# Reordered and unrolled PE work in the edge-count phase, the output projection and the attention numerators, with the key feature map spread over DVE units

A Trainium2 kernel in raw Bass, reviewed for correctness before it was run.

## The reference

~~~python
import numpy as np
import jax
import jax.numpy as jnp
def _softmax(x, axis=-1):
    return jax.nn.softmax(x, axis=axis)
def _gelu(x):
    return jax.nn.gelu(x, approximate=True)
def _silu(x):
    return jax.nn.silu(x)
def _sigmoid(x):
    return jax.nn.sigmoid(x)
def _layernorm(x, axis=-1, eps=1e-05):
    m = jnp.mean(x, axis=axis, keepdims=True)
    v = jnp.var(x, axis=axis, keepdims=True)
    return (x - m) / jnp.sqrt(v + eps)
def _scatter_add(tgt, idx, src, axis=0):
    return tgt.at[idx].add(src)
def _segment_sum(src, seg, n):
    return jax.ops.segment_sum(src, seg, n)
kernel_name = 'mk_gps_d1_gnn_r32_6d92fe'
def setup_inputs(seed: int=0):
    np.random.seed(seed)
    _w = jnp.asarray
    def _rec_inputs():
        import jax
        import jax.numpy as jnp
        _gk = jax.random.key(seed)
        x = -0.0003019 + 1 * jax.random.normal(jax.random.fold_in(_gk, 1), (625, 1024), jnp.float32)
        src = jax.random.randint(jax.random.fold_in(_gk, 2), (10000,), 0, 625, jnp.int32)
        dst = jax.random.randint(jax.random.fold_in(_gk, 3), (10000,), 0, 625, jnp.int32)
        _o = jnp.argsort(dst, stable=True)
        src = src[_o]
        dst = dst[_o]
        return (x, src, dst)
    x, src, dst = _rec_inputs()
    def _L0_gnn_setup():
        import jax, jax.numpy as jnp
        import numpy as np
        N, IN_FEAT, OUT_FEAT, HEADS, E = (625, 1024, 256, 4, 10000)
        NEG_SLOPE = 0.2
        key = jax.random.key(seed)
        k1, k2, k3, k4, k5, k6 = jax.random.split(key, 6)
        h = jax.random.normal(k1, (N, IN_FEAT), dtype=jnp.float32)
        src = jax.random.randint(k2, (E,), 0, N, dtype=jnp.int32)
        dst = jax.random.randint(k3, (E,), 0, N, dtype=jnp.int32)
        W = jax.random.normal(k4, (HEADS, IN_FEAT, OUT_FEAT), dtype=jnp.float32) * (1.0 / np.sqrt(IN_FEAT))
        a_l = jax.random.normal(k5, (HEADS, OUT_FEAT), dtype=jnp.float32) * (1.0 / np.sqrt(OUT_FEAT))
        a_r = jax.random.normal(k6, (HEADS, OUT_FEAT), dtype=jnp.float32) * (1.0 / np.sqrt(OUT_FEAT))
        return {'h': h, 'W': W, 'a_l': a_l, 'a_r': a_r, 'src': src, 'dst': dst}
    _L0_gnn_all = _L0_gnn_setup()
    _L0_gnn_in = {k: v for k, v in _L0_gnn_all.items() if k in ('W', 'a_l', 'a_r')}
    del _L0_gnn_all
    def _L0_mix_setup():
        import jax, jax.numpy as jnp
        import numpy as np
        B, S, D_MODEL, N_HEADS = (4, 256, 1024, 16)
        D_K = D_MODEL // N_HEADS
        key = jax.random.key(seed)
        k1, k2, k3 = jax.random.split(key, 3)
        x = jax.random.normal(k1, (B, S, D_MODEL), dtype=jnp.float32)
        w_qkv = jax.random.normal(k2, (D_MODEL, 3 * D_MODEL), dtype=jnp.float32) * (1.0 / np.sqrt(D_MODEL))
        w_o = jax.random.normal(k3, (D_MODEL, D_MODEL), dtype=jnp.float32) * (1.0 / np.sqrt(D_MODEL))
        return {'x': x, 'w_qkv': w_qkv, 'w_o': w_o}
    _L0_mix_all = _L0_mix_setup()
    _L0_mix_in = {k: v for k, v in _L0_mix_all.items() if k in ('w_qkv', 'w_o')}
    del _L0_mix_all
    def _L0_ffn_setup():
        import jax, jax.numpy as jnp
        import numpy as np
        IN_FEATURES = 1024
        OUT_FEATURES = 1024
        B, S = (8, 128)
        key = jax.random.key(seed)
        kx, kw = jax.random.split(key)
        x = jax.random.normal(kx, (B, S, IN_FEATURES), dtype=jnp.float32)
        weight = jax.random.normal(kw, (OUT_FEATURES, IN_FEATURES), dtype=jnp.float32) * 0.1
        bias = jnp.zeros((OUT_FEATURES,), dtype=jnp.float32)
        return {'x': x, 'weight': weight, 'bias': bias}
    _L0_ffn_all = _L0_ffn_setup()
    _L0_ffn_in = {k: v for k, v in _L0_ffn_all.items() if k in ('weight', 'bias')}
    del _L0_ffn_all
    return {'x': x, 'src': src, 'dst': dst, 'L0_gnn_W': _L0_gnn_in['W'], 'L0_gnn_a_l': _L0_gnn_in['a_l'], 'L0_gnn_a_r': _L0_gnn_in['a_r'], 'L0_mix_w_qkv': _L0_mix_in['w_qkv'], 'L0_mix_w_o': _L0_mix_in['w_o'], 'L0_ffn_weight': _L0_ffn_in['weight'], 'L0_ffn_bias': _L0_ffn_in['bias']}
def reference(x, src, dst, L0_gnn_W, L0_gnn_a_l, L0_gnn_a_r, L0_mix_w_qkv, L0_mix_w_o, L0_ffn_weight, L0_ffn_bias):
    import jax
    import jax.numpy as jnp
    def _L0_gnn_ref(h, W, a_l, a_r, src, dst):
        import jax, jax.numpy as jnp
        import numpy as np
        N, IN_FEAT, OUT_FEAT, HEADS, E = (625, 1024, 256, 4, 10000)
        NEG_SLOPE = 0.2
        z = jnp.einsum('ni,hif->nhf', h, W)
        el = jnp.einsum('nhf,hf->nh', z, a_l)
        er = jnp.einsum('nhf,hf->nh', z, a_r)
        e = jax.nn.leaky_relu(el[src] + er[dst], NEG_SLOPE)
        m = jax.ops.segment_max(e, dst, num_segments=N)
        ex = jnp.exp(e - m[dst])
        s = jax.ops.segment_sum(ex, dst, num_segments=N)
        alpha = ex / s[dst]
        out = jax.ops.segment_sum(alpha[:, :, None] * z[src], dst, num_segments=N)
        return out.reshape(N, HEADS * OUT_FEAT)
    def _L0_mix_ref(x, w_qkv, w_o):
        import jax, jax.numpy as jnp
        import numpy as np
        B, S, D_MODEL, N_HEADS = (4, 256, 1024, 16)
        D_K = D_MODEL // N_HEADS
        b, s, dm = x.shape
        h, d = (N_HEADS, D_K)
        qkv = (x @ w_qkv).reshape(b, s, 3, h, d)
        q, k, v = (qkv[:, :, 0], qkv[:, :, 1], qkv[:, :, 2])
        q = jax.nn.elu(q) + 1.0
        k = jax.nn.elu(k) + 1.0
        kv = jnp.einsum('bnhd,bnhf->bhdf', k, v)
        k_sum = k.sum(axis=1)
        numerator = jnp.einsum('bnhd,bhdf->bnhf', q, kv)
        denominator = jnp.einsum('bnhd,bhd->bnh', q, k_sum)[..., None] + 1e-06
        attn = (numerator / denominator).reshape(b, s, dm)
        return attn @ w_o
    def _L0_ffn_ref(x, weight, bias):
        import jax, jax.numpy as jnp
        import numpy as np
        IN_FEATURES = 1024
        OUT_FEATURES = 1024
        B, S = (8, 128)
        w_scale = jnp.mean(jnp.abs(weight))
        q_weight = jnp.sign(weight) * (jnp.abs(weight) > 0.5 * w_scale).astype(weight.dtype)
        i_scale = jnp.max(jnp.abs(x)) / 127.0
        q_input = jnp.clip(jnp.round(x / i_scale), -128.0, 127.0)
        out = jnp.einsum('bsk,ok->bso', q_input, q_weight) * w_scale * i_scale
        out = out + bias
        return out
    xn = _layernorm(x, axis=-1)
    x = x + _L0_gnn_ref(xn, L0_gnn_W, L0_gnn_a_l, L0_gnn_a_r, src, dst) + _L0_mix_ref(xn[None], L0_mix_w_qkv, L0_mix_w_o)[0]
    x = x + _L0_ffn_ref(_layernorm(x, axis=-1)[None], L0_ffn_weight, L0_ffn_bias)[0]
    return x
_drawn_inputs = setup_inputs
def setup_inputs(seed=0):
    import zlib
    import numpy as np
    out = dict(_drawn_inputs(seed))
    spreads = {'L0_ffn_bias': (0.0, 0.1)}
    factors = {}
    for name, (base, spread) in spreads.items():
        noise = np.random.default_rng([zlib.crc32(name.encode()), seed]).standard_normal(out[name].shape)
        drawn = base * np.exp(spread * noise) if base else spread * noise
        out[name] = jnp.asarray(drawn.astype(out[name].dtype))
    for name, factor in factors.items():
        out[name] = (out[name] * factor).astype(out[name].dtype)
    return out
~~~

## The kernel before

This version passed the check below.

Parts that the change does not touch are left out, as marked.

~~~python
import concourse.bass as bass
from concourse import mybir
from contextlib import ExitStack
def gps_layer(nc, x, edges, a_lr, weights, ffn_weights, bias, out):
    f32, f32r, bf16 = mybir.dt.float32, mybir.dt.float32r, mybir.dt.bfloat16
    f16, i16, i32, fp8 = mybir.dt.float16, mybir.dt.int16, mybir.dt.int32, mybir.dt.float8e4
    ALU, ACT = mybir.AluOpType, mybir.ActivationFunctionType
    AX = mybir.AxisListType
    ds = bass.ds
    N, D = x.shape
    P = 125
    NT = N // P
    KT = D // 128
    HEADS, F = 4, 256
    CH = 512
    DK, PAIR = 64, 128
    NPAIR = D // PAIR
    HP = NPAIR // 2
    E = edges.shape[1]
    ET = E // P
    SEG = ET // NT
    RING = SEG // 2
    STATS_AT = [0, 1, 2, 3, 5, 6, 6, 7]
    QUAD = 4
    HALF = (N + 1) // 2 + 1
    NPAD = 2 * ((N + 1) // 2)
    BASE = 4096
    GROUP_SEGS = [(0, 1), (2, 3), (4,)]
    NG = len(GROUP_SEGS)
    assert max(len(g) for g in GROUP_SEGS) * SEG * P < BASE and NT * P == N and ET * P == E
    MAGIC = 12582912.0
    NEG = -1.0e38
    NEG_FLOOR = -4.0e37
    SLOPE, LN_EPS, DEN_EPS = 0.2, 1e-5, 1e-6
    Z_CH, KV_CH = 2, 4
    N1 = N // 2 // 2 * 2
    HALVES = [(slice(0, N1), slice(0, N1)), (slice(N1 - N % 2, N), slice(N1, N))]
    RQ = (Z_CH + KV_CH) * KT
    UPS = 2 * NT
    NU = D // CH * KT
    ctx = ExitStack()
    with ctx:
        base = (nc.sbuf_base + 31) // 32 * 32
        AREA = 60480
        RAW, WHI, WLO = 126016, 134208, 142400
        KVO, CNT, MSK, ELB, GAT = 150592, 154752, 161024, 167296, 172320
        PHI, TERN, TMP, FRAW, IOTA, END = 174752, 184992, 193184, 203424, 207520, 208800
        ctx.enter_context(nc.sbuf_tensor("arena", [128, END], mybir.dt.uint8))
        def at(name, shape, dtype, offset):
            return nc.alloc_sbuf_tensor_at(name, shape, dtype, offset=base + offset)
        def sb(name, shape, dtype=f32):
            return ctx.enter_context(nc.sbuf_tensor(name, shape, dtype))
# ... lines 53 to 113 left out
        ps = ctx.enter_context(nc.psum_tensor("ps", [128, 8, 512], f32))
        pt_ps = ps[:, 5:8, :].rearrange("p b (c q) -> p (b c) q", q=128)
        AGG = 7
        def sem(name):
            return ctx.enter_context(nc.semaphore(name))
# ... lines 119 to 151 left out
        num_done, at_den, at_rec, attn_ready = sem("num_done"), sem("at_den"), sem("at_rec"), sem("attn_ready")
        attn_t, attn_hi, attn_lo = sem("attn_t"), sem("attn_hi"), sem("attn_lo")
        wo_done, x1, centred_in = sem("wo_done"), sem("x1"), sem("centred_in")
        ln_b, ln_p = sem("ln_b"), sem("ln_p")
        gm, gm_ps = sem("gm"), sem("gm_ps")
        quant, quant_ps, quant_ready = sem("quant"), sem("quant_ps"), sem("quant_ready")
        biased, ffn_done, y_ready, stored = sem("biased"), sem("ffn_done"), sem("y_ready"), sem("stored")
        LNB = 10
        PARTS = [(0, CH), (CH, D)]
        LAST_PARTS = [(0, CH), (CH, CH + CH // 2), (CH + CH // 2, D)]
        LNS = 9
        ELS = 4
        TERN_FIRST = 6
        NUNIT = HEADS * NT
        UNIT_STEPS = [5, 6, 7, 9, 10, 11, 12, 13, 14, 15]
        EL_STEP = 2
        def unit(u):
            return u // NT, u % NT
        def stream_q(i):
            return RQ + i if i < QUAD else RQ + QUAD + 2 * (i - QUAD) + 1
        def stream_o(i):
            return RQ + QUAD + 2 * i if i < NU - QUAD else RQ + NU + i
        NSTREAM = RQ + 2 * NU
        EARLY = RQ + QUAD
        PB = [3, 3, 2]
        def wo_bank(t, i):
            return 2 * (t % 2) + i
        block = ctx.enter_context(nc.Block())
        @block.sync
        def _(sp):
            sp.dma_start(edge_i[:], edges.rearrange("a (p t) -> p a t", p=P)).then_inc(edges_in, 16)
# ... lines 183 to 199 left out
            QA = EARLY // QUAD + 1
# ... lines 201 to 224 left out
        def _(pool):
            pool.iota(iota[:], [[1, NPAD]], base=0, channel_multiplier=0,
                      allow_small_or_imprecise_dtypes=True).then_inc(consts, 1)
            pool.memset(zeros[:], 0.0).then_inc(consts, 1)
            pool.memset(ones[:], 1.0).then_inc(consts, 1)
            pool.memset(ident[:], 0.0).then_inc(consts, 1)
# ... lines 231 to 263 left out
            for t in range(NT):
                pool.wait_ge(centred_in, t + 1)
                pool.tensor_tensor(x_sb[:, t, :], x_sb[:, t, :], bias_sb[:], ALU.add).then_inc(biased, 1)
        @block.scalar
        def _(act):
# ... lines 269 to 288 left out
            def copy_counts(g):
                for nt in range(NT):
                    act.wait_ge(count_done, g * NT + nt + 1)
                    act.activation(packed[:, g, nt, :], ps[:P, nt, :HALF], ACT.Copy).then_inc(bank_free, 1)
            def abs_of(pair):
                for u in (2 * pair, 2 * pair + 1):
# ... lines 295 to 313 left out
            copy_counts(2)
            def step_split(ci, k, q):
                s = k % QUAD
                act.wait_ge(raw_in[s], q * 16 + 16)
                if k < KT - 1:
                    act.wait_ge(w_used, ci * (KT - 1) + (k + 1))
                else:
                    act.wait_ge(proj_done, ci * NT + NT)
                hi_unit(s)
            with act.Fori(0, Z_CH) as c:
                for k in range(KT - 1):
                    step_split(c, k, c * 2 + (k // QUAD + 1))
                for nt in range(NT):
                    act.wait_ge(proj_done, c * NT + (nt + 1))
                    act.wait_ge(z_used, c * NT + (nt + 1))
                    act.activation(tmp[:, nt, :], ps[:P, nt, :], ACT.Copy).then_inc(bank_free, 1)
                step_split(c, KT - 1, c * 2 + 2)
                for nt in range(NT):
                    act.wait_ge(bank_free, (c + NG) * NT + (nt + 1))
                    act.activation(z_hi[:, nt, ds(c * CH, CH)], tmp[:, nt, :], ACT.Copy).then_inc(z_hi_ready, 1)
            def phi(dst, ci, round_, between):
                def exp(nt):
                    act.wait_ge(k_min, round_ * NT + (nt + 1))
                    act.activation(dst[:, nt, :], dst[:, nt, :], ACT.Exp).then_inc(k_exp, 1)
                for nt in range(NT):
                    act.wait_ge(proj_done, ci * NT + (nt + 1))
                    act.wait_ge(k_ready, round_ * NT + (nt + 1))
                    act.activation(tmp[:, nt, :], ps[:P, nt, :], ACT.Copy).then_inc(bank_free, 1)
                between()
                for nt in range(NT):
# ... lines 344 to 350 left out
            with act.Fori(0, 2) as j:
                for g in range(2 * KT):
# ... lines 353 to 370 left out
                    elif g == 2 * KT - 1:
                        for nt in range(NT):
# ... lines 373 to 375 left out
                            act.activation(v_sb[:, nt, :, 0:PAIR],
                                           ps[:P, nt, :].rearrange("p (r f) -> p r f", f=PAIR),
                                           ACT.Copy).then_inc(bank_free, 1)
                        split()
                    else:
                        split()
            def hi_at(dst, pos):
                act.wait_ge(raw_in[pos % QUAD], 16 * (pos // QUAD + 1))
                act.activation(dst, w_raw[:, pos % QUAD, :], ACT.Copy).then_inc(w_hi_ready, 1)
            def hi_q(i):
                if i + QUAD < NU:
                    if i % 2 == 0:
                        act.wait_ge(w_used, (Z_CH + KV_CH) * (KT - 1) + i // 2 + 1)
                    else:
                        act.wait_ge(q_done, i + 1)
# ... lines 391 to 428 left out
        def _(dve):
            def rstd_step(i, c, signal, n):
# ... lines 431 to 437 left out
                elif i == 2:
                    dve.tensor_scalar(c[:, 4:5], c[:, 3:4], -0.5, 1.5, ALU.mult, ALU.add).then_inc(signal, 1)
                else:
                    dve.tensor_tensor(c[:, 6:7], c[:, 4:5], c[:, 2:3], ALU.mult).then_inc(signal, 1)
            dve.wait_ge(edges_in, 16)
            dve.tensor_copy(dst_f[:], edge_i[:, 1, :]).then_inc(idx, 1)
            dve.tensor_scalar(half_i[:, 0, :], edge_i[:, 0, :], 1, None, ALU.arith_shift_right).then_inc(idx, 1)
            dve.tensor_scalar(half_i[:, 1, :], edge_i[:, 0, :], 1, None, ALU.bitwise_and).then_inc(idx, 1)
            dve.wait_ge(idx, 3)
            dve.tensor_copy(src_half[:], half_i[:, 0, :]).then_inc(idx, 1)
            dve.tensor_scalar(src_worth[:], half_i[:, 1, :], float(BASE - 1), 1.0, ALU.mult, ALU.add).then_inc(idx, 1)
            dve.wait_ge(idx, 5)
            dve.wait_ge(consts, 5)
            def onehots(n, s):
                dve.wait_ge(oh_used, n * SEG + (s + 1))
                dve.tensor_scalar(onehot_dst[:, s % RING, :], iota[:], dst_f[:, ds(n * SEG + s, 1)], None,
                                  ALU.is_equal).then_inc(oh_ready, 1)
                dve.tensor_scalar(onehot_src[:, s % RING, :], iota[:, :HALF], src_half[:, ds(n * SEG + s, 1)],
                                  src_worth[:, ds(n * SEG + s, 1)], ALU.is_equal, ALU.mult).then_inc(oh_ready, 1)
            def statistics(n, step):
                row = x_sb[:, ds(n, 1), :].rearrange("p a d -> p (a d)")
# ... lines 459 to 466 left out
                elif step == 3:
                    dve.wait_ge(ln_a, n * LNS + 3)
                    dve.tensor_scalar(c[:, 0:1], mv[:, 1:2], LN_EPS, None, ALU.add).then_inc(ln_a, 1)
                    dve.tensor_scalar(c[:, 7:8], mv[:, 0:1], -1.0, None, ALU.mult).then_inc(ln_a, 1)
                else:
                    if step == 4:
# ... lines 473 to 490 left out
            ups = 0
            dve.wait_ge(bank_free, NG * NT)
            for g in range(NG):
                pk, un, cs = packed[:, g, :, :], unpack[:], csum[:]
                dve.tensor_scalar(un, pk, -BASE / 2.0 + 48.0, 1.0 / BASE, ALU.add, ALU.mult).then_inc(up, 1)
                ups += 1
                dve.wait_ge(up, ups)
                dve.tensor_scalar(un, un, MAGIC, MAGIC, ALU.add, ALU.subtract).then_inc(up, 1)
                ups += 1
                dve.wait_ge(up, ups)
                dve.scalar_tensor_tensor(pk, un, -float(BASE), pk, ALU.mult, ALU.add).then_inc(up, 1)
                if g == 0:
                    dve.tensor_copy(cs, un).then_inc(up, 1)
                elif g < NG - 1:
                    dve.tensor_tensor(cs, cs, un, ALU.add).then_inc(up, 1)
                else:
                    dve.tensor_tensor(counts[:, :, 1:NPAD:2], cs[:, :, :NPAD // 2], un[:, :, :NPAD // 2],
                                      ALU.add).then_inc(up, 1)
                ups += 2
                dve.wait_ge(up, ups)
            for g in range(1, NG - 1):
                dve.tensor_tensor(packed[:, 0, :, :], packed[:, 0, :, :], packed[:, g, :, :], ALU.add).then_inc(up, 1)
                ups += 1
                dve.wait_ge(up, ups)
            dve.tensor_tensor(counts[:, :, 0:NPAD:2], packed[:, 0, :, :NPAD // 2],
                              packed[:, NG - 1, :, :NPAD // 2], ALU.add).then_inc(up, 1)
            ups += 1
            dve.wait_ge(up, ups)
# ... lines 519 to 524 left out
            def take_z(c):
                for nt in range(NT):
                    for a in range(2):
                        for side in range(2):
                            if a == 0 and side == 0:
                                dve.wait_ge(bank_free, (c + NG) * NT + (nt + 1))
                            dve.wait_ge(el, (c * NT + nt) * ELS + (2 * a + side + 1))
                            col = side * HEADS + 2 * c + a
# ... lines 533 to 546 left out
                                          ALU.mult).then_inc(diag_ready, 1)
            take_z(0)
            dve.wait_ge(fs_ps, 1)
            dve.tensor_scalar(scales[:, 0:1], ps[:, 7, 0:1], 1.0 / (D * D), None, ALU.mult).then_inc(fscale, 1)
            diagonals(0)
            dve.wait_ge(fscale, 2)
            dve.tensor_scalar(scales[:, 1:2], scales[:, 0:1], 0.5, None, ALU.mult).then_inc(fscale, 1)
            dve.tensor_scalar(scales[:, 2:3], scales[:, 0:1], -0.5, None, ALU.mult).then_inc(fscale, 1)
            dve.wait_ge(fscale, 4)
            take_z(1)
            dve.wait_ge(z_used, (1 + Z_CH) * NT)
            diagonals(1)
            dve.sem_inc(k_ready, NT)
            dve.memset(v_sb[:, :, :, PAIR:PAIR + 1], 1.0).then_inc(ones_v, 1)
            dve.sem_inc(pr, 1)
            def phi(dst, round_, ci):
                def end(nt):
                    dve.wait_ge(k_exp, round_ * NT + (nt + 1))
                    dve.scalar_tensor_tensor(dst[:, nt, :], tmp[:, nt, :], 1.0, dst[:, nt, :],
                                             ALU.add, ALU.max).then_inc(k_ready, 1)
                for nt in range(NT):
                    dve.wait_ge(bank_free, (ci + NG) * NT + (nt + 1))
                    dve.tensor_scalar(dst[:, nt, :], tmp[:, nt, :], 0.0, None, ALU.min).then_inc(k_min, 1)
                    if nt >= 1:
                        end(nt - 1)
                end(NT - 1)
            def scores(u, j):
                a, dt = unit(u)
                un = j * UPS + u
                er = sm[:, u, 5:6]
                s0 = un * 6
                dve.tensor_scalar(er, elr[:, dt, ds(j * 2 + (HEADS + a), 1)], 0.0, None, ALU.add).then_inc(st, 1)
                dve.tensor_tensor_reduce(
                    out=score[:, u % 2, :], in0=no_edge[:, dt, :N],
                    in1=el_rows[:, a, :], scale=1.0, scalar=2 * NEG,
                    op0=ALU.add, op1=ALU.max, accum_out=sm[:, u, 0:1]).then_inc(st, 1)
                dve.wait_ge(st, s0 + 2)
                dve.tensor_scalar(sm[:, u, 1:2], sm[:, u, 0:1], er, NEG_FLOOR, ALU.add, ALU.max).then_inc(st, 1)
                dve.wait_ge(st, s0 + 3)
                dve.scalar_tensor_tensor(sm[:, u, 4:5], sm[:, u, 1:2], SLOPE, sm[:, u, 1:2],
                                         ALU.mult, ALU.max).then_inc(st, 1)
                dve.wait_ge(st, s0 + 4)
                dve.tensor_tensor(sm[:, u, 2:3], er, sm[:, u, 4:5], ALU.subtract).then_inc(st, 1)
                dve.scalar_tensor_tensor(sm[:, u, 3:4], er, SLOPE, sm[:, u, 4:5],
                                         ALU.mult, ALU.subtract).then_inc(st, 1)
            def probs(u, j):
                a, dt = unit(u)
                un = j * UPS + u
                dve.wait_ge(exps, un * 2 + 2)
                dve.tensor_tensor(exp_a[:], exp_a[:], exp_b[:], ALU.max).then_inc(pr, 1)
                dve.wait_ge(pr, un * 2 + 2)
                dve.tensor_tensor_reduce(out=prob[:, u % 2, :], in0=exp_a[:], in1=counts[:, dt, :N], scale=1.0,
# ... lines 599 to 605 left out
            def add_gat(u, j):
                a, dt = unit(u)
                un = j * UPS + u
                dve.tensor_scalar(rsum[:, u:u + 1], ssum[:, u:u + 1], 1e-30, None, ALU.max).then_inc(rs, 1)
                dve.wait_ge(rs, un * 2 + 1)
                dve.reciprocal(rsum[:, u:u + 1], rsum[:, u:u + 1]).then_inc(rs, 1)
                dve.wait_ge(rs, un * 2 + 2)
                dve.wait_ge(agg_done, un + 2)
                cols = ds(j * 2 * F + a * F, F)
                dve.scalar_tensor_tensor(x_sb[:, dt, cols], ps[:P, AGG, :F], rsum[:, u:u + 1],
                                         x_sb[:, dt, cols], ALU.mult, ALU.add).then_inc(agg_free, 1)
            with dve.Fori(0, 2) as j:
                dve.wait_ge(up, ups)
                dve.wait_ge(el_free, j * 2 + 2)
                scores(0, j)
                scores(1, j)
                probs(0, j)
                for u in range(UPS):
                    if UNIT_STEPS[u] == KT + 1:
                        phi(k_sb, j, j * 2 + Z_CH)
                    take(u, j)
                    if u + 2 < UPS:
                        scores(u + 2, j)
                    if u + 1 < UPS:
                        probs(u + 1, j)
                    add_gat(u, j)
                for b in range(2):
                    dve.wait_ge(kv_done, j * 2 + (b + 2))
                    dve.wait_ge(kv_zero, 1)
                    for h in range(2):
                        rws = slice(h * DK, (h + 1) * DK)
                        src = ps[rws, 5 + b, :2 * (PAIR + 1)].rearrange("p (r f) -> p r f", f=PAIR + 1)
                        dst = kv_blocks[rws, ds(j * HP + 2 * b, 2), :]
                        dve.tensor_copy(dst[:, :, h * DK:(h + 1) * DK], src[:, :, h * DK:(h + 1) * DK]).then_inc(kv_free, 1)
                        dve.tensor_copy(dst[:, :, PAIR + h:PAIR + h + 1], src[:, :, PAIR:PAIR + 1]).then_inc(kv_free, 1)
            def ternary(u):
                b, c, k = u % 2, u // KT, u % KT
                dve.wait_ge(f_in[b], 16 * ((NU + u) // 2 + 1))
                if u >= 2:
                    dve.wait_ge(f_tern, u - 1)
                dve.tensor_scalar(above[:, b, :], f_raw[:, b, :], scales[:, 1:2], None, ALU.is_gt,
                                  saturate=False).then_inc(f_above, 1)
                dve.wait_ge(f_above, u + 1)
                dve.scalar_tensor_tensor(tern[:, k, c * CH:(c + 1) * CH], f_raw[:, b, :], scales[:, 2:3],
                                         above[:, b, :], ALU.is_lt, ALU.subtract,
                                         saturate=False).then_inc(f_tern, 1)
            def attention(t, parts):
                for b in parts:
                    dve.wait_ge(num_done, 3 * t + b + 1)
                    src, dv = num_of(b), den_of(t, b)
                    dve.tensor_scalar(dv, src[:, :, PAIR:PAIR + 2], DEN_EPS, None, ALU.add).then_inc(at_den, 1)
                for b in parts:
                    dve.wait_ge(at_den, 3 * t + b + 1)
                    dve.reciprocal(den_of(t, b), den_of(t, b)).then_inc(at_rec, 1)
                for b in parts:
# ... lines 661 to 665 left out
                    for h in range(2):
                        dve.tensor_tensor(dst[:, :, h * DK:(h + 1) * DK], src[:, :, h * DK:(h + 1) * DK],
                                          dv[:, :, h:h + 1].broadcast_to([P, n, DK]), ALU.mult).then_inc(attn_ready, 1)
            def num_of(b):
                return ps[:P, 7 - b, :PB[b] * (PAIR + 2)].rearrange("p (r f) -> p r f", f=PAIR + 2)
            def den_of(t, b):
                return den[:, t % 2, 6 * b:6 * b + 2 * PB[b]].rearrange("p (r h) -> p r h", h=2)
            def attn_split(t, b):
                dve.wait_ge(attn_hi, 2 * t + b + 1)
                sl = (slice(None), slice(4 * b, 4 * b + 4), slice(t * P, (t + 1) * P))
                dve.tensor_tensor(act_lo[sl], ps[:, 4 + b, :].rearrange("p (c q) -> p c q", q=128)[:, :, :P],
                                  act_hi[sl].bitcast(f32), ALU.subtract).then_inc(attn_lo, 1)
            def q_ps(r, h):
                cols, kept = HALVES[h]
                return ps[:, 2 * (r % 2) + h, kept.start - cols.start:kept.stop - cols.start]
            for r in range(NPAIR):
# ... lines 682 to 689 left out
                for h, (_, kept) in enumerate(HALVES):
                    dve.wait_ge(q_done, 2 * r + h + 1)
                    dve.tensor_scalar(q_t[:, r, kept], q_ps(r, h), 0.0, None,
                                      ALU.min).then_inc(q_min, 1)
                for h, (_, kept) in enumerate(HALVES):
                    dve.wait_ge(q_exp, 2 * r + h + 1)
                    dve.scalar_tensor_tensor(q_t[:, r, kept], q_ps(r, h), 1.0,
                                             q_t[:, r, kept], ALU.add, ALU.max).then_inc(q_ready, 1)
            def second_ln(t):
                parts = LAST_PARTS if t == NT - 1 else PARTS
                n, c = LNB * t, ln[:, t, :]
                piece = min(hi - lo for lo, hi in parts)
                for i, (lo, hi) in enumerate(parts):
# ... lines 703 to 709 left out
                    dve.tensor_reduce(extremes[:, t, 2 * i + 1:2 * i + 2], x_sb[:, t, lo:hi], axis=AX.X,
                                      op=ALU.min).then_inc(x1, 1)
                    for at_ in range(lo, hi, piece):
                        last = dve.bn_stats(bn[:, at_ // piece, :], x_sb[:, t, at_:at_ + piece])
                        last.then_inc(x1 if at_ + piece == hi else ln_p, 1)
                np_ = len(parts)
                dve.wait_ge(x1, 3 * (2 * t + np_))
# ... lines 717 to 719 left out
                dve.wait_ge(ln_b, n + 1)
                dve.tensor_scalar(c[:, 0:1], mv[:, 1:2], LN_EPS, None, ALU.add).then_inc(ln_b, 1)
                dve.tensor_scalar(c[:, 7:8], mv[:, 0:1], -1.0, None, ALU.mult).then_inc(ln_b, 1)
                dve.wait_ge(ln_b, n + 3)
                dve.tensor_scalar(extremes[:, t, :2 * np_], extremes[:, t, :2 * np_], c[:, 7:8], None,
                                  ALU.add).then_inc(ln_b, 1)
                dve.wait_ge(ln_b, n + 4)
                dve.tensor_reduce(c[:, 8:9], extremes[:, t, :2 * np_], axis=AX.X, op=ALU.max,
                                  apply_absolute_value=True).then_inc(ln_b, 1)
                dve.wait_ge(ln_std, NT + t + 1)
                for i in range(4):
# ... lines 731 to 734 left out
                else:
                    dve.scalar_tensor_tensor(amax[:, t:t + 1], c[:, 8:9], c[:, 6:7], amax[:, t - 1:t],
                                             ALU.mult, ALU.max).then_inc(ln_b, 1)
            attention(0, [2])
            attn_split(0, 1)
# ... lines 740 to 747 left out
            dve.wait_ge(gm, 1)
            dve.tensor_scalar(scales[:P, 3:4], scales[:P, 6:7], 1.0 / 127.0, None, ALU.mult).then_inc(gm, 1)
            dve.wait_ge(gm, 2)
            dve.reciprocal(scales[:P, 4:5], scales[:P, 3:4]).then_inc(gm, 1)
            dve.wait_ge(gm, 3)
            dve.tensor_scalar(ln[:, :, 5], ln[:, :, 6], scales[:P, 4:5], None, ALU.mult).then_inc(gm, 1)
            dve.wait_ge(gm, 4)
            def quantise(t):
                for h in range(2):
                    dve.wait_ge(centred_in, t + 1)
                    dve.tensor_scalar(rows[:, t % 2, h * CH:(h + 1) * CH], centred[:, t, h * CH:(h + 1) * CH],
                                      ln[:, t, 5:6], 127.0, ALU.mult, ALU.min).then_inc(quant, 1)
                for h in range(2):
                    dve.wait_ge(quant, 4 * t + h + 1)
                    dve.tensor_scalar(rows[:, t % 2, h * CH:(h + 1) * CH], rows[:, t % 2, h * CH:(h + 1) * CH],
                                      -128.0, MAGIC, ALU.max, ALU.add).then_inc(quant, 1)
            def finish(t):
                dve.wait_ge(biased, t + 1)
                for c in range(2):
                    dve.wait_ge(ffn_done, 2 * t + c + 1)
                    dve.scalar_tensor_tensor(x_sb[:, t, c * CH:(c + 1) * CH], ps[:P, 2 * (t % 2) + c, :],
                                             scales[:P, 5:6], x_sb[:, t, c * CH:(c + 1) * CH],
                                             ALU.mult, ALU.add).then_inc(y_ready, 1)
            quantise(0)
            dve.scalar_tensor_tensor(scales[:P, 5:6], scales[:P, 3:4], -1.0, scales[:P, 0:1],
# ... lines 773 to 780 left out
        @block.tensor
        def _(pe):
            def three_pass(dst, a, b, first, last):
                pe.matmul(dst, a[0], b[0], start=first, stop=False)
                pe.matmul(dst, a[0], b[1], start=False, stop=False)
                return pe.matmul(dst, a[1], b[0], start=False, stop=last)
            def row_transposes(n):
                pe.wait_ge(row_ready, n + 1)
                for b in range(2):
                    if n > 0:
                        pe.wait_ge(row_t_in, 2 * (n - 1) + b + 1)
                    for c in range(4):
                        last = pe.transpose(pt_ps[:, 4 * b + c, :P],
                                            rows[:, n % 2, (4 * b + c) * 128:(4 * b + c + 1) * 128], ident[:P, :P])
                    last.then_inc(row_t, 1)
            def count(half, end):
                with pe.Fori(half, end) as q:
                    for s in range(RING):
                        pe.wait_ge(oh_ready, q * (2 * RING) + (2 * s + 2))
                        for nt in range(NT):
                            last = pe.matmul(ps[:P, nt, :HALF], onehot_dst[:, s, nt * P:(nt + 1) * P],
                                             onehot_src[:, s, :], start=False, stop=False)
                        last.then_inc(oh_used, 1)
            pe.sem_inc(oh_used, RING)
            pe.wait_ge(consts, 5)
            for g, segs in enumerate(GROUP_SEGS):
                for nt in range(NT):
                    if g > 0:
                        pe.wait_ge(bank_free, (g - 1) * NT + nt + 1)
                    pe.matmul(ps[:P, nt, :HALF], zeros[:], iota[:, :HALF], start=True, stop=False)
                for n in segs:
                    if n >= 1:
                        row_transposes(n - 1)
                    if n < NT - 1:
                        count(2 * n, 2 * n + 2)
                    else:
                        count(2 * n, 2 * n + 1)
                        row_transposes(n)
                        count(2 * n + 1, 2 * n + 2)
                    if n == segs[-1]:
                        for nt in range(NT):
                            pe.matmul(ps[:P, nt, :HALF], zeros[:], iota[:, :HALF], start=False,
                                      stop=True).then_inc(count_done, 1)
            pe.wait_ge(act_ready, 2 * NT)
            def step(ci, k, unit_no, slot):
                pe.wait_ge(w_ready, unit_no)
                for nt in range(NT):
                    if k == 0:
                        pe.wait_ge(bank_free, (ci + NG - 1) * NT + (nt + 1))
                    rws = slice(nt * P, (nt + 1) * P)
                    last = three_pass(ps[:P, nt, :], (act_hi[:, k, rws], act_lo[:, k, rws]),
                                      (w_hi[:, slot, :], w_lo[:, slot, :]), k == 0, k == KT - 1)
                    if k == KT - 1:
                        last.then_inc(proj_done, 1)
                if k < KT - 1:
                    last.then_inc(w_used, 1)
            pe.wait_ge(fscale, 1)
            pe.matmul(ps[:, 7, 0:1], ones[:], abs_sum[:, NU:NU + 1], start=True, stop=True).then_inc(fs_ps, 1)
            with pe.Fori(0, Z_CH) as c:
                for k in range(KT):
# ... lines 841 to 845 left out
            with pe.Fori(0, 2) as j:
                for g in range(2 * KT):
# ... lines 848 to 869 left out
                    if u is not None:
# ... lines 871 to 873 left out
                        for s in range(NT):
                            last = three_pass(ps[:P, AGG, :F], (pt_hi[:, s, :], pt_lo[:, s, :]),
                                              (z_hi[:, s, cols], z_lo[:, s, cols]), s == 0, s == NT - 1)
                        last.then_inc(agg_done, 1)
                pe.wait_ge(bank_free, (j * 2 + (Z_CH + 1 + NG)) * NT + NT)
                pe.wait_ge(k_ready, j * NT + 2 * NT)
                for b in range(2):
                    for r in range(2):
                        pr_ = 2 * b + r
                        for nt in range(NT):
                            last = pe.matmul(ps[:, 5 + b, r * (PAIR + 1):(r + 1) * (PAIR + 1)],
                                             k_sb[:, nt, pr_ * PAIR:(pr_ + 1) * PAIR], v_sb[:, nt, pr_, :],
                                             start=nt == 0, stop=nt == NT - 1)
                    last.then_inc(kv_done, 1)
            def numerator(t, b):
                for r in range(3 * b, 3 * b + PB[b]):
                    if t == 0:
                        pe.wait_ge(q_ready, 2 * r + 1)
                    elif t == 1 and r == 0:
                        pe.wait_ge(q_ready, 2 * NPAIR)
                    i = r - 3 * b
                    last = pe.matmul(ps[:P, 7 - b, i * (PAIR + 2):(i + 1) * (PAIR + 2)],
                                     q_t[:, r, t * P:(t + 1) * P], kv_blocks[:, r, :], start=True, stop=True)
                last.then_inc(num_done, 1)
            def attn_transposes(t, b):
                pe.wait_ge(attn_ready, 6 * t + 4 + 2 * b)
                if t > 0:
                    pe.wait_ge(attn_lo, 2 * t - 1 + b)
                for c in range(4):
                    last = pe.transpose(ps[:, 4 + b, c * 128:c * 128 + P],
                                        rows[:, t % 2, (4 * b + c) * 128:(4 * b + c + 1) * 128], ident[:P, :P])
# ... lines 905 to 913 left out
                            pe.wait_ge(q_ready, 2 * (r - 2) + h + 1)
                        last = three_pass(ps[:, 2 * (r % 2) + h, :cols.stop - cols.start], (w_hi[:, slot, blk], w_lo[:, slot, blk]),
                                          (act_hi[:, k, cols], act_lo[:, k, cols]), k == 0, k == KT - 1)
                        if k == KT - 1:
                            last.then_inc(q_done, 1)
                if i % 2 == 0:
                    last.then_inc(w_used, 1)
                if i == 8:
                    pe.wait_ge(kv_free, 2 * 8 + 1)
                    pe.wait_ge(agg_free, NUNIT + 1)
                    numerator(0, 0)
                elif i == 12:
                    numerator(0, 1)
                elif i == 14:
                    attn_transposes(0, 0)
            def product(t, i, half):
                lo, hi = (LAST_PARTS if t == NT - 1 else PARTS)[i]
                for k in range(4 * half, 4 * half + 4):
                    if t == 0:
                        pe.wait_ge(w_ready, stream_o(lo // CH * KT + k) + 1)
                    if k % 4 == 0:
                        pe.wait_ge(attn_lo, 2 * t + half + 1)
                    if k == 0:
                        if t < 2:
                            pe.wait_ge(q_ready, 2 * NPAIR - 2 + 2 * t)
                        else:
                            pe.wait_ge(x1, 3 * (2 * (t - 2) + i % 2) + 1 if i < 2 else 3 * 2 * (t - 1) + 1)
                    rws = slice(t * P, (t + 1) * P)
                    last = three_pass(ps[:P, wo_bank(t, i), :hi - lo], (act_hi[:, k, rws], act_lo[:, k, rws]),
                                      (wo_hi[:, k, lo:hi], wo_lo[:, k, lo:hi]), k == 0, k == KT - 1)
                if half == 1:
                    last.then_inc(wo_done, 1)
            product(0, 0, 0)
            numerator(0, 2)
            product(0, 1, 0)
            attn_transposes(0, 1)
            numerator(1, 0)
            numerator(1, 1)
            product(0, 0, 1)
            numerator(1, 2)
            attn_transposes(1, 0)
            attn_transposes(1, 1)
            product(0, 1, 1)
            for t in range(1, NT):
                if t + 1 < NT:
                    pe.wait_ge(attn_lo, 2 * (t + 1))
                    for b in range(3):
                        numerator(t + 1, b)
                product(t, 0, 0)
                product(t, 0, 1)
                product(t, 1, 0)
                if t + 1 < NT:
                    for b in range(2):
                        attn_transposes(t + 1, b)
                product(t, 1, 1)
            for half in range(2):
                product(NT - 1, 2, half)
            pe.wait_ge(ln_b, LNB * NT)
            pe.matmul(ps[:P, 4, :P], amax[:, NT - 1:NT].broadcast_to([P, P]), ident[:P, :P],
                      start=True, stop=True).then_inc(gm_ps, 1)
            def quant_transposes(t):
                for b in range(2):
                    pe.wait_ge(quant, 4 * t + 3 + b)
                    if t > 0:
                        pe.wait_ge(quant_ready, 2 * (t - 1) + b + 1)
                    for c in range(4):
                        last = pe.transpose(ps[:, 6 + b, c * 128:c * 128 + P],
                                            rows[:, t % 2, (4 * b + c) * 128:(4 * b + c + 1) * 128], ident[:P, :P])
                    last.then_inc(quant_ps, 1)
            quant_transposes(0)
            pe.wait_ge(f_tern, NU)
            for t in range(NT):
# ... lines 986 to 995 left out
def _units(w):
    rows, cols = w.shape
    return w.reshape(rows // 128, 128, cols // 512, 512).transpose(2, 0, 1, 3).reshape(-1, 128, 512)
def _lay_out(src, dst, W, a_l, a_r, w_qkv, w_o, weight):
    import numpy as np
    heads, d, f = W.shape
# ... lines 1002 to 1019 left out
def kernel(x, src, dst, L0_gnn_W, L0_gnn_a_l, L0_gnn_a_r, L0_mix_w_qkv, L0_mix_w_o, L0_ffn_weight, L0_ffn_bias):
# ... lines 1021 to 1029 left out
    args = [nc.dram_tensor(k, v.shape, mybir.dt.from_np(v.dtype), kind="ExternalInput").ap()
            for k, v in arrays.items()]
    out = nc.dram_tensor("out_0", x.shape, mybir.dt.float32, kind="ExternalOutput").ap()
# ... lines 1033 to 1036 left out
~~~

## The change

The change removes idle time on PE and DVE. The edge-count accumulation is unrolled so that the first and last one-hot matmuls of each group open and close the PSUM banks, which replaces the separate zero matmuls. Row transposes move behind the first half segment of a new group. DVE issues all key minima at one unit and spreads the five final steps over five units. The output projection is cut at arbitrary k, so that its matmuls fill the waits around numerators and transposes.

~~~diff
--- before.py
+++ after.py
@@ -163,8 +163,9 @@
         ELS = 4
         TERN_FIRST = 6
         NUNIT = HEADS * NT
         UNIT_STEPS = [5, 6, 7, 9, 10, 11, 12, 13, 14, 15]
+        PHI_UNIT = UNIT_STEPS.index(KT + 1)
         EL_STEP = 2
         def unit(u):
             return u // NT, u % NT
         def stream_q(i):
@@ -558,19 +559,15 @@
             diagonals(1)
             dve.sem_inc(k_ready, NT)
             dve.memset(v_sb[:, :, :, PAIR:PAIR + 1], 1.0).then_inc(ones_v, 1)
             dve.sem_inc(pr, 1)
-            def phi(dst, round_, ci):
-                def end(nt):
-                    dve.wait_ge(k_exp, round_ * NT + (nt + 1))
-                    dve.scalar_tensor_tensor(dst[:, nt, :], tmp[:, nt, :], 1.0, dst[:, nt, :],
-                                             ALU.add, ALU.max).then_inc(k_ready, 1)
-                for nt in range(NT):
-                    dve.wait_ge(bank_free, (ci + NG) * NT + (nt + 1))
-                    dve.tensor_scalar(dst[:, nt, :], tmp[:, nt, :], 0.0, None, ALU.min).then_inc(k_min, 1)
-                    if nt >= 1:
-                        end(nt - 1)
-                end(NT - 1)
+            def phi_min(j, nt):
+                dve.wait_ge(bank_free, (j * 2 + (Z_CH + NG)) * NT + (nt + 1))
+                dve.tensor_scalar(k_sb[:, nt, :], tmp[:, nt, :], 0.0, None, ALU.min).then_inc(k_min, 1)
+            def phi_end(j, nt):
+                dve.wait_ge(k_exp, j * NT + (nt + 1))
+                dve.scalar_tensor_tensor(k_sb[:, nt, :], tmp[:, nt, :], 1.0, k_sb[:, nt, :],
+                                         ALU.add, ALU.max).then_inc(k_ready, 1)
             def scores(u, j):
                 a, dt = unit(u)
                 un = j * UPS + u
                 er = sm[:, u, 5:6]
@@ -620,15 +617,19 @@
                 scores(0, j)
                 scores(1, j)
                 probs(0, j)
                 for u in range(UPS):
-                    if UNIT_STEPS[u] == KT + 1:
-                        phi(k_sb, j, j * 2 + Z_CH)
+                    first = PHI_UNIT
+                    if u == first:
+                        for nt in range(NT):
+                            phi_min(j, nt)
                     take(u, j)
                     if u + 2 < UPS:
                         scores(u + 2, j)
                     if u + 1 < UPS:
                         probs(u + 1, j)
+                    if first <= u < first + NT:
+                        phi_end(j, u - first)
                     add_gat(u, j)
                 for b in range(2):
                     dve.wait_ge(kv_done, j * 2 + (b + 2))
                     dve.wait_ge(kv_zero, 1)
@@ -792,36 +793,35 @@
                     for c in range(4):
                         last = pe.transpose(pt_ps[:, 4 * b + c, :P],
                                             rows[:, n % 2, (4 * b + c) * 128:(4 * b + c + 1) * 128], ident[:P, :P])
                     last.then_inc(row_t, 1)
-            def count(half, end):
-                with pe.Fori(half, end) as q:
-                    for s in range(RING):
-                        pe.wait_ge(oh_ready, q * (2 * RING) + (2 * s + 2))
-                        for nt in range(NT):
-                            last = pe.matmul(ps[:P, nt, :HALF], onehot_dst[:, s, nt * P:(nt + 1) * P],
-                                             onehot_src[:, s, :], start=False, stop=False)
-                        last.then_inc(oh_used, 1)
+            def edge_tiles(q, which, first=False, last=False):
+                for s in which:
+                    pe.wait_ge(oh_ready, q * (2 * RING) + (2 * s + 2))
+                    opens, closes = first and s == 0, last and s == RING - 1
+                    for nt in range(NT):
+                        if opens and g > 0:
+                            pe.wait_ge(bank_free, (g - 1) * NT + nt + 1)
+                        mm = pe.matmul(ps[:P, nt, :HALF], onehot_dst[:, s, nt * P:(nt + 1) * P],
+                                       onehot_src[:, s, :], start=opens, stop=closes)
+                        if closes:
+                            mm.then_inc(count_done, 1)
+                    if not closes:
+                        mm.then_inc(oh_used, 1)
             pe.sem_inc(oh_used, RING)
             pe.wait_ge(consts, 5)
             for g, segs in enumerate(GROUP_SEGS):
-                for nt in range(NT):
-                    if g > 0:
-                        pe.wait_ge(bank_free, (g - 1) * NT + nt + 1)
-                    pe.matmul(ps[:P, nt, :HALF], zeros[:], iota[:, :HALF], start=True, stop=False)
                 for n in segs:
-                    if n >= 1:
+                    if n >= 1 and n != segs[0]:
                         row_transposes(n - 1)
-                    if n < NT - 1:
-                        count(2 * n, 2 * n + 2)
-                    else:
-                        count(2 * n, 2 * n + 1)
+                    edge_tiles(2 * n, range(RING), n == segs[0])
+                    if n >= 1 and n == segs[0]:
+                        row_transposes(n - 1)
+                    if n == NT - 1:
                         row_transposes(n)
-                        count(2 * n + 1, 2 * n + 2)
+                    edge_tiles(2 * n + 1, range(RING), False, n == segs[-1])
                     if n == segs[-1]:
-                        for nt in range(NT):
-                            pe.matmul(ps[:P, nt, :HALF], zeros[:], iota[:, :HALF], start=False,
-                                      stop=True).then_inc(count_done, 1)
+                        pe.sem_inc(oh_used, 1)
             pe.wait_ge(act_ready, 2 * NT)
             def step(ci, k, unit_no, slot):
                 pe.wait_ge(w_ready, unit_no)
                 for nt in range(NT):
@@ -885,8 +885,12 @@
                                              k_sb[:, nt, pr_ * PAIR:(pr_ + 1) * PAIR], v_sb[:, nt, pr_, :],
                                              start=nt == 0, stop=nt == NT - 1)
                     last.then_inc(kv_done, 1)
             def numerator(t, b):
+                if t > 0 and b < 2:
+                    pe.wait_ge(attn_ready, 6 * t)
+                elif t > 0:
+                    pe.wait_ge(attn_lo, 2 * t)
                 for r in range(3 * b, 3 * b + PB[b]):
                     if t == 0:
                         pe.wait_ge(q_ready, 2 * r + 1)
                     elif t == 1 and r == 0:
@@ -925,50 +929,50 @@
                 elif i == 12:
                     numerator(0, 1)
                 elif i == 14:
                     attn_transposes(0, 0)
-            def product(t, i, half):
+            def product(t, i, k0, k1):
                 lo, hi = (LAST_PARTS if t == NT - 1 else PARTS)[i]
-                for k in range(4 * half, 4 * half + 4):
+                for k in range(k0, k1):
                     if t == 0:
                         pe.wait_ge(w_ready, stream_o(lo // CH * KT + k) + 1)
                     if k % 4 == 0:
-                        pe.wait_ge(attn_lo, 2 * t + half + 1)
+                        pe.wait_ge(attn_lo, 2 * t + k // 4 + 1)
                     if k == 0:
                         if t < 2:
                             pe.wait_ge(q_ready, 2 * NPAIR - 2 + 2 * t)
                         else:
                             pe.wait_ge(x1, 3 * (2 * (t - 2) + i % 2) + 1 if i < 2 else 3 * 2 * (t - 1) + 1)
                     rws = slice(t * P, (t + 1) * P)
                     last = three_pass(ps[:P, wo_bank(t, i), :hi - lo], (act_hi[:, k, rws], act_lo[:, k, rws]),
                                       (wo_hi[:, k, lo:hi], wo_lo[:, k, lo:hi]), k == 0, k == KT - 1)
-                if half == 1:
+                if k1 == KT:
                     last.then_inc(wo_done, 1)
-            product(0, 0, 0)
+            H, T2, E1 = KT // 2, KT - 2, 1
+            product(0, 0, 0, H)
+            product(0, 1, 0, E1)
             numerator(0, 2)
-            product(0, 1, 0)
+            product(0, 1, E1, H)
             attn_transposes(0, 1)
             numerator(1, 0)
             numerator(1, 1)
-            product(0, 0, 1)
             numerator(1, 2)
+            product(0, 0, H, KT)
+            product(0, 1, H, T2)
             attn_transposes(1, 0)
             attn_transposes(1, 1)
-            product(0, 1, 1)
+            product(0, 1, T2, KT)
             for t in range(1, NT):
                 if t + 1 < NT:
-                    pe.wait_ge(attn_lo, 2 * (t + 1))
                     for b in range(3):
                         numerator(t + 1, b)
-                product(t, 0, 0)
-                product(t, 0, 1)
-                product(t, 1, 0)
+                product(t, 0, 0, KT)
+                product(t, 1, 0, H)
                 if t + 1 < NT:
                     for b in range(2):
                         attn_transposes(t + 1, b)
-                product(t, 1, 1)
-            for half in range(2):
-                product(NT - 1, 2, half)
+                product(t, 1, H, KT)
+            product(NT - 1, 2, 0, KT)
             pe.wait_ge(ln_b, LNB * NT)
             pe.matmul(ps[:P, 4, :P], amax[:, NT - 1:NT].broadcast_to([P, P]), ident[:P, :P],
                       start=True, stop=True).then_inc(gm_ps, 1)
             def quant_transposes(t):
~~~

## The check

The check is the build for the chip, then a run in the instruction-level simulator with its race detector on. The run must end, and the outputs must be finite and agree with the reference within bounds. The ways it can end:

A. it passes
B. a data race: two accesses to the same memory (SBUF, PSUM or DRAM) that nothing orders, a PSUM bank conflict among them
C. a semaphore race: a wait that different increments can meet, or an increment or clear that is not ordered with a wait and can change what the wait sees
D. deadlock or hang: instructions wait on each other for ever, whether the build finds the cycle, the simulator stops, or the run times out
E. NaN or inf turns up in an output or on the way
F. wrong values: finite, but they differ from the reference by more than the check allows
G. a read of memory that was never written or still holds another tile's data, or an access out of bounds
H. the build refuses the kernel: no space, an operand or instruction that the hardware rules do not allow, or a check of the builder such as low-precision accumulation
I. the chip stops the program with an error

## The review, before the run

**Edge counting, one-hot ring (least trusted).** DVE writes slot `s % RING` after `dve.wait_ge(oh_used, n * SEG + (s + 1))`, and PE reads it. The total is unchanged: 8 initial, 77 from matmuls and 3 from the new `pe.sem_inc(oh_used, 1)`, which is 88, the same as 8 + 80 before.

The kind of increment has changed. The closing tile's matmuls carry `count_done`, and slot 7 is released by a separate instruction. For `onehots(2, 7)` DVE waits for 40, which is 8 + 31 tiles + that `sem_inc`. The Trainium skill's page "PSUM — Partial Sum Buffer" says that an increment on a trailing sequencer instruction is no completion signal. Read strictly, slot 7 could be rewritten under the closing matmuls. The increment could also overtake tile 30's and satisfy the wait for 39.

Two things may cover it. If the simulator keeps `sem_inc` in PE stream order, it publishes the earlier matmuls. If, just ahead of slot 6 or 7, DVE waits for an ACT step that follows `copy_counts(0)`, DVE is ordered through `count_done` before it reaches slot 6 or 7. The ACT order is in omitted lines, so this stays open. Waiting on `count_done` before the `sem_inc` would close it.

**Row transposes moved.** For n = 2 and n = 4, `row_transposes(n - 1)` now follows the eight tiles of `edge_tiles(2 * n, ...)`. Those tiles need `onehots(n, 0..7)`. `STATS_AT` spreads the statistics steps over a segment, and DVE probably waits for the ACT square root of row n before it has issued all of them. If ACT evacuated row n-1 before that square root, the engines would form a cycle. The order is not shown. The transposes use banks 5 and 6, clear of count banks 0 to 4.

**Count banks.** `start=opens` overwrites exactly the region that is later accumulated, after `pe.wait_ge(bank_free, (g - 1) * NT + nt + 1)` for that bank. `count_done` rises 5 per group in nt order, matching `g * NT + nt + 1` in `copy_counts`. The closure over `g` is read while the group loop runs. Safe.

**Key feature map.** `PHI_UNIT` is 3, so `phi_end` runs at units 3 to 7 of 10. `k_min`, `k_exp` and `k_ready` still rise by 5 per trip. ACT overwrites `tmp` in trip 1 only after `k_ready` passes `round_ * NT + (nt + 1)`. PE reads `k_sb` after `j * NT + 2 * NT`. Trip 1's `phi_min` follows the `kv_done` waits of trip 0. All minima are issued before `take(3)`, so ACT's exponentials never wait for a later DVE step. Safe on the lines shown.

**Numerators.** Banks 7 and 6 are read only by `attention(t-1)`, which is finished at `attn_ready` 6t. Bank 5 is shared with the second transpose block, whose last reader raises `attn_lo` to 2t. Both waits are in `numerator`. `numerator(1, 2)` moves ahead of `product(0, 0, H, KT)` but keeps its wait for `attn_lo` 2. From t = 1 the strongest wait equals the old one.

**Projection pieces.** The ranges 0–1, 1–4, 4–6, 6–8 cover k once, with start at 0, stop at 7 and one `wo_done` per (t, i). k = 4 still waits `attn_lo` 2t + 2, and k = 0 keeps its bank-reuse wait. `product(0, 1, 0, E1)` needs stream position RQ + 20, behind q position RQ + 27, which is already consumed. `product(0, 1, H, T2)` now needs o(12) and o(13), positions RQ + 28 and 29, before `attn_transposes(1, 0)`. That would block only if ACT converted them after `attn_hi` of t = 1, which is unlikely.

**Numerics.** Integer counts stay below `BASE`. The removed matmuls added zero. The order of projection sums within a bank is unchanged. No new shapes, dtypes or allocations appear.

The split parameters (`which`, `E1`, `T2`) read like code tuned against the simulator, which argues against a plain hang or a reported race.

A 0.61, B 0.15, C 0.09, D 0.09, E 0.005, F 0.025, G 0.01, H 0.015, I 0.005.

Forecast: A.

## The result

The version failed with a semaphore race.

~~~text
SemaphoreRace: PE (I-3185) increments semaphore 119:oh_used from 39 to 40 and is not ordered after DVE (I-5546)'s wait for it >= 33, which can be met by PE (I-3142) (incremented it to 33) and also by this update: on hardware the wait may pass after either.
~~~

## The repair

A later version passed the same check. Against the failing version:

~~~diff
--- before.py
+++ after.py
@@ -788,45 +788,44 @@
             def row_transposes(n):
                 pe.wait_ge(row_ready, n + 1)
                 for b in range(2):
                     if n > 0:
                         pe.wait_ge(row_t_in, 2 * (n - 1) + b + 1)
                     for c in range(4):
                         last = pe.transpose(pt_ps[:, 4 * b + c, :P],
                                             rows[:, n % 2, (4 * b + c) * 128:(4 * b + c + 1) * 128], ident[:P, :P])
                     last.then_inc(row_t, 1)
-            def edge_tiles(q, which, first=False, last=False):
-                for s in which:
+            def edge_tiles(q, opens=False):
+                for s in range(RING):
                     pe.wait_ge(oh_ready, q * (2 * RING) + (2 * s + 2))
-                    opens, closes = first and s == 0, last and s == RING - 1
                     for nt in range(NT):
-                        if opens and g > 0:
+                        if opens and s == 0 and q > 0:
                             pe.wait_ge(bank_free, (g - 1) * NT + nt + 1)
-                        mm = pe.matmul(ps[:P, nt, :HALF], onehot_dst[:, s, nt * P:(nt + 1) * P],
-                                       onehot_src[:, s, :], start=opens, stop=closes)
-                        if closes:
-                            mm.then_inc(count_done, 1)
-                    if not closes:
-                        mm.then_inc(oh_used, 1)
+                        last = pe.matmul(ps[:P, nt, :HALF], onehot_dst[:, s, nt * P:(nt + 1) * P],
+                                         onehot_src[:, s, :], start=opens and s == 0, stop=False)
+                    last.then_inc(oh_used, 1)
             pe.sem_inc(oh_used, RING)
             pe.wait_ge(consts, 5)
             for g, segs in enumerate(GROUP_SEGS):
                 for n in segs:
-                    if n >= 1 and n != segs[0]:
+                    if n > segs[0]:
                         row_transposes(n - 1)
-                    edge_tiles(2 * n, range(RING), n == segs[0])
-                    if n >= 1 and n == segs[0]:
+                        with pe.Fori(2 * n, 2 * n + 2) as q:
+                            edge_tiles(q)
+                        continue
+                    edge_tiles(2 * n, opens=True)
+                    if n > 0:
                         row_transposes(n - 1)
                     if n == NT - 1:
                         row_transposes(n)
-                    edge_tiles(2 * n + 1, range(RING), False, n == segs[-1])
-                    if n == segs[-1]:
-                        pe.sem_inc(oh_used, 1)
+                    edge_tiles(2 * n + 1)
+                for nt in range(NT):
+                    pe.matmul(ps[:P, nt, :2], zeros[:], iota[:, :2], start=False, stop=True).then_inc(count_done, 1)
             pe.wait_ge(act_ready, 2 * NT)
             def step(ci, k, unit_no, slot):
                 pe.wait_ge(w_ready, unit_no)
                 for nt in range(NT):
                     if k == 0:
                         pe.wait_ge(bank_free, (ci + NG - 1) * NT + (nt + 1))
                     rws = slice(nt * P, (nt + 1) * P)
                     last = three_pass(ps[:P, nt, :], (act_hi[:, k, rws], act_lo[:, k, rws]),
                                       (w_hi[:, slot, :], w_lo[:, slot, :]), k == 0, k == KT - 1)
~~~

## Why

**The fault.** In `edge_tiles`, the closing tile of each group gives its matmuls `mm.then_inc(count_done, 1)` and skips `mm.then_inc(oh_used, 1)`. Its ring slot is released by a separate instruction, `pe.sem_inc(oh_used, 1)`. So `oh_used` is raised in two ways. Most increments come with the completion of a matmul, and one per group comes from an instruction that reads no slot and is not attached to the matmuls before it.

**The arithmetic.** `RING` is 8 and `SEG` is 16. After `pe.sem_inc(oh_used, RING)` the semaphore is 8, and tile i, counted from 0, raises it to 9 + i. Group 0 has tiles 0 to 31. Tile 30 brings it to 39, so the update "from 39 to 40" is the `sem_inc` that ends group 0. The value 33 belongs to tile 24, which is `q` = 3, `s` = 0.

The instruction numbers agree. After the last matmul of tile 24 (I-3142) come seven tiles of one wait and five matmuls, 42 instructions. The next is I-3185, the `sem_inc`.

`onehots` waits for `n * SEG + (s + 1)`, and 33 is n = 2, s = 0. That call refills slot 0, which tile 24 reads.

**Why 33 is the first.** Before tile 31, PE waits for `oh_ready` 64, raised by `onehots(1, 15)`, which itself follows DVE's wait for 32. The `sem_inc` is therefore ordered after every wait up to 32. From there to the `sem_inc`, PE waits for nothing that DVE does later, so the wait for 33 is unordered with it. If tiles 0 to 23 have completed, the count is 32. An early `sem_inc` makes it 33 while tile 24 may still read slot 0. Tile 25's increment is unordered with that wait too, but matmuls complete in program order, so it cannot arrive before tile 24's.

The waits for 34 to 38 have the same weakness. Unless the omitted ACT lines order DVE behind `count_done` before slots 6 and 7, so has the wait for 39, and the wait for 40 can pass on tile 30 plus the `sem_inc` while tile 31 still reads slot 7. Group 1's `sem_inc` (71 to 72) has the same form against the wait for 65. Group 2's has no later wait on `oh_used` in the printed code. None of these was reported separately.

**What repairs it.** Two changes act together. `last.then_inc(oh_used, 1)` now stands on the last matmul of every tile, and `pe.sem_inc(oh_used, 1)` is gone. Every increment after the initial 8 now marks a completed tile, so 33 means that tiles 0 to 24 are done. This is a cure: the slot release is again tied to the read. The two-column matmuls `pe.matmul(ps[:P, nt, :2], zeros[:], iota[:, :2], start=False, stop=True).then_inc(count_done, 1)` make this possible. They add zero and carry `count_done`, so the tile's last matmul is free to carry `oh_used`.

**What has nothing to do with it.** `pe.Fori(2 * n, 2 * n + 2)` with `continue`, `q > 0` in place of `g > 0`, and `n > segs[0]` leave the order of tiles and transposes as it was. The opening by `start=opens and s == 0` is kept. The repair does not touch `phi_min`, `phi_end`, `numerator` or `product`, and the repaired version passes with them.

**Not settled.** Waiting on `count_done` for the group before the `sem_inc` should also order it after tile 31 (not run). The report names a semaphore race only, so it does not show whether a slot was really overwritten in the simulated run.

## On a chip

It could do harm. The Trainium skill's page "PSUM — Partial Sum Buffer" says that an increment on a sequencer instruction can fire while earlier matmuls are still in flight, so DVE could rewrite a one-hot slot that PE is still reading and the edge counts would be silently wrong. The page counts semaphore operations, like its nop, among the sequencer-only instructions, and the message's "on hardware the wait may pass after either" agrees; whether the timing would ever expose it was not run.

## The review in hindsight

The review named the cause but chose another letter. It singled out the `sem_inc`, cited the rule on trailing sequencer instructions, and wrote that the increment "could also overtake tile 30's and satisfy the wait for 39". That is the reported semaphore race with a different number. It then gave C 0.09 and forecast A.

The step that went wrong is "Two things may cover it." The first cover depended on the simulator keeping `sem_inc` in PE stream order, against the rule just cited. The second, ACT's `copy_counts(0)` before DVE "reaches slot 6 or 7", could protect at most the waits for 39 and 40.

The question not asked was which is the first DVE wait that PE has not already forced. PE's last wait before the `sem_inc` is `oh_ready` 64, which covers DVE up to `onehots(1, 15)` and its wait for 32. The waits for 33 to 38 lie before slot 6 of n = 2, so the second cover never reached them. Printed lines alone show this.

The remark that `E1` and `T2` look tuned "against the simulator" carried weight that no line supports.

The findings on projection pieces, numerators and the key feature map held. The repaired version keeps those lines, and the transpose order, and passes.

## What to carry to other kernels

When a tile's last matmul gets a different semaphore, check what now releases the buffer it reads. A standalone increment on the issuing engine, with no wait for the matmuls before it and no explicit drain in between, is not their completion, and on a counting semaphore it can stand in for any of several earlier completions, not only its own. To test it, find the last wait by which the incrementing engine is ordered behind the consumer, and examine every later wait of that consumer. A small extra matmul that adds zero can carry the second signal, so that both increments stay on engine instructions; where it writes columns that the group has already written, it has to accumulate (`start=False` here), since otherwise it overwrites them with zero.
